# A change to a kernel

A Trainium2 kernel in raw Bass. Each change is traced through the code before it is run; then its result is given, and at the end why.

## The inputs

From the reference program:

~~~python
kernel_name = 'mk_dlrm_tower_d1_rec_r8_ce9ed8'
~~~

The reference program's inputs, by name, type and shape:

~~~text
dense_ctx: float32 [1024, 16]
ids: int32 [1024, 39]
tbl_0: float32 [1250, 16]
tbl_1: float32 [12500, 16]
tbl_2: float32 [12500, 16]
tbl_3: float32 [125000, 16]
tbl_4: float32 [1000, 16]
tbl_5: float32 [1000, 16]
tbl_6: float32 [12500, 16]
tbl_7: float32 [12500, 16]
tbl_8: float32 [125000, 16]
tbl_9: float32 [1000, 16]
tbl_10: float32 [1250, 16]
tbl_11: float32 [1000, 16]
tbl_12: float32 [1000, 16]
tbl_13: float32 [1250, 16]
tbl_14: float32 [125000, 16]
tbl_15: float32 [1250, 16]
tbl_16: float32 [125000, 16]
tbl_17: float32 [1000, 16]
tbl_18: float32 [1000, 16]
tbl_19: float32 [125000, 16]
tbl_20: float32 [12500, 16]
tbl_21: float32 [125000, 16]
tbl_22: float32 [12500, 16]
tbl_23: float32 [12500, 16]
tbl_24: float32 [1250, 16]
tbl_25: float32 [1250, 16]
tbl_26: float32 [12500, 16]
tbl_27: float32 [125000, 16]
tbl_28: float32 [1000, 16]
tbl_29: float32 [125000, 16]
tbl_30: float32 [1250, 16]
tbl_31: float32 [1250, 16]
tbl_32: float32 [125000, 16]
tbl_33: float32 [1250, 16]
tbl_34: float32 [1250, 16]
tbl_35: float32 [12500, 16]
tbl_36: float32 [125000, 16]
tbl_37: float32 [12500, 16]
tbl_38: float32 [12500, 16]
W_top1: float32 [400, 512]
b_top1: float32 [512]
W_top2: float32 [512, 256]
b_top2: float32 [256]
W_top3: float32 [256, 1]
L0_rec_W0: float32 [128, 1521]
L0_rec_b0: float32 [128]
L0_rec_W1: float32 [128, 4992]
L0_rec_b1: float32 [128]
L0_rec_W2: float32 [128, 4992]
L0_rec_b2: float32 [128]
~~~

## The kernel

This version passes the check below.

~~~python
from contextlib import ExitStack
import concourse.bass as bass
from concourse import mybir
P = 128
B, F, D, H = 1024, 39, 16, 128
TILES = B // P
GB = P // D
GPT = P // GB
SHIFTS = (F + 1) // 2
WRAP = F + SHIFTS - 1
SPK = P // F
KR = SPK * F
KT = -(-SHIFTS // SPK)
KLAST = (SHIFTS - (KT - 1) * SPK) * F
QG = 4
QUARTERS = GPT // QG
QC = QG * P
LAYOUTS = SHIFTS + SPK
NDENSE, N1, N2 = 16, 512, 256
SPARE = 64
FJ = F + 1
JC = 4
CHUNKS = -(-F // JC)
DVE_CHUNKS = [1, 4, 6, 9]
ACT_CHUNKS = [0, 2, 3, 5, 7, 8]
DC, AC = len(DVE_CHUNKS), len(ACT_CHUNKS)
ACT_BANKS = 3
SLOTS = 4
STEPS = F - AC * JC
RING = AC - 1
POOL_STEPS = RING - 1
OWN = 2 + JC
PARTS = OWN + JC
PAIR = 2
PPT = GPT // PAIR
ZLEAD, XLEAD = 4, 3
L0_PLACES = [(0, 4), (0, 5), (0, 6), (0, 8), (0, 9), (1, 0), (1, 1)]
X_F_LOADS = [(0, F), (F, 16), (F + 16, WRAP - F - 16)]
XF = 16 * len(X_F_LOADS)
EARLY = 24
GATHER_PLACES = [1, 2, 4]
F32 = mybir.dt.float32
F32R = mybir.dt.float32r
I32 = mybir.dt.int32
ALU = mybir.AluOpType
ACT = mybir.ActivationFunctionType
AX_X = mybir.AxisListType.X
def wait(eng, sem, t, per_tile, n):
    if isinstance(t, int) and t * per_tile + n <= 0:
        return
    eng.wait_ge(sem, t * per_tile + n)
def chunk_j(c):
    start = JC * c - (c > DVE_CHUNKS[-1]) * (CHUNKS * JC - F)
    return range(start, start + JC - (c == DVE_CHUNKS[-1]) * (CHUNKS * JC - F))
def dve_steps(n):
    return n // DC * STEPS + n % DC * JC
def dlrm_cin_kernel(nc, tables, ids, dense_t, w0a, w0b, b0, w1_t, b1, w2_t, b2,
                    wt1, bt1, wt2, bt2, wt3, identity, spreads, row_mask, turned, out):
    ctx = ExitStack()
    with ctx:
        def sb(name, shape, dt=F32):
            return ctx.enter_context(nc.sbuf_tensor(name, shape, dt))
        def pb(name):
            return ctx.enter_context(nc.psum_tensor(name, [P, 512], F32))
        def sem(name):
            return ctx.enter_context(nc.semaphore(name))
        w1_hi = sb("w1_hi", [P, F * H], F32R)
        w1_lo = sb("w1_lo", [P, F * H], F32R)
        w2 = sb("w2", [P, F, H])
        w0_hi = sb("w0_hi", [KR, KT, H], F32R)
        w0_lo = sb("w0_lo", [KR, KT, H], F32R)
        wt1_z = sb("wt1_z", [P, 3, N1])
        wt2_sb = sb("wt2_sb", [P, N1 // P, N2])
        wt3_sb = sb("wt3_sb", [P, N2 // P])
        bt1_sb = sb("bt1_sb", [P, N1 // P])
        bt2_sb = sb("bt2_sb", [P, N2 // P])
        b0_sb = sb("b0_sb", [P, 1])
        b0_16 = sb("b0_16", [P, 1])
        b1_rows = sb("b1_rows", [P, H])
        b2_sb = sb("b2_sb", [P, 1])
        b2_16 = sb("b2_16", [P, 1])
        ident = sb("ident", [P, P])
        mask = sb("mask", [P, GB])
        ids_tile = sb("ids_tile", [P, F], I32)
        emb = sb("emb", [P, WRAP * D])
        x_f = sb("x_f", [P, P, D])
        x_bd = sb("x_bd", [P, GPT, F])
        x_now = sb("x_now", [P, 4, FJ])
        x_same = sb("x_same", [P, 2, QC])
        x_shift = sb("x_shift", [P, 2, KT, QC])
        z = sb("z", [P, KT, P])
        z_hi = sb("z_hi", [P, 2, KT, PAIR * P], F32R)
        z_lo = sb("z_lo", [P, 2, KT, PAIR * P], F32R)
        x1_hi = sb("x1_hi", [P, 4 * P], F32R)
        x1_lo = sb("x1_lo", [P, 4 * P], F32R)
        scaled = sb("scaled", [P, SLOTS, JC * H])
        w0_two = scaled[0:KR, :, :].rearrange("p s n -> p (s n)")[:, 0:2 * KT * H].rearrange(
            "p (a k h) -> p a k h", a=2, k=KT)
        parts = sb("parts", [P, 2, PARTS, H])
        spread = parts[0:WRAP, :, :, :].rearrange("f a p h -> f (a p h)")[:, 0:(KT + 1) * KR].rearrange(
            "f (n r) -> f n r", n=KT + 1)
        x2 = sb("x2", [P, 2, H])
        x_diag = sb("x_diag", [P, 2, GB, FJ])
        g_sb = sb("g_sb", [P, FJ, P])
        w1_raw = g_sb[:, 0:F, :].rearrange("k j h -> k (j h)")
        res0 = sb("res0", [P, P])
        z_top = sb("z_top", [P, 3, P])
        h1 = sb("h1", [P, N1 // P, P])
        h2 = sb("h2", [P, N2 // P, P])
        spare = x_f[SPARE:SPARE + NDENSE, :, :].rearrange("p b d -> p (b d)")
        dense, wt1_dense, y_sb = spare[:, 0:P], spare[:, P:P + N1], spare[0:1, P + N1:P + N1 + P]
        y_act = [pb(f"y_act{n}") for n in range(ACT_BANKS)]
        y_dve = [pb("y_dve0"), pb("y_dve1")]
        cin0_bank = pb("cin0")
        cin0 = cin0_bank[:, 0:PAIR * P]
        g_ps = pb("g_ps")
        misc = pb("misc")
        one_banks = [misc, g_ps, y_act[0], y_act[1]]
        two_banks = [y_act[2], y_dve[0]]
        first_banks = [y_act[2], y_dve[0], y_dve[1], cin0_bank, *one_banks]
        s_ids = sem("ids_loaded")
        s_gather = sem("gathered")
        s_w1 = sem("w1_loaded")
        s_w0 = sem("w0_loaded")
        s_w2 = sem("w2_loaded")
        s_const = sem("consts_loaded")
        s_dense = sem("dense_loaded")
        s_top = sem("top_loaded")
        s_ones = sem("ones_set")
        s_w1hi = sem("w1_hi_made")
        s_w1lo = sem("w1_lo_made")
        s_w0sum = sem("w0_summed")
        s_w0hi = sem("w0_hi_made")
        s_w0lo = sem("w0_lo_made")
        s_zhi = sem("z_hi_made")
        s_zlo = sem("z_lo_made")
        s_bias = sem("biases_made")
        s_x_one = sem("first_x_transposed")
        s_xt = sem("x_transposed")
        s_turned = sem("x_turned_in_dram")
        s_xf = sem("x_f_written")
        s_xbd = sem("x_bd_written")
        s_z = sem("z_made")
        s_now = sem("x_now_made")
        s_wrap = sem("emb_wrapped")
        s_spread = sem("first_quarter_spread")
        s_first_act = sem("first_quarter_written_by_act")
        s_first_dve = sem("first_quarter_written_by_dve")
        s_lay = [sem("x_laid_out_even"), sem("x_laid_out_odd")]
        s_cin0 = sem("cin0_summed")
        s_x1hi = sem("x1_hi_made")
        s_x1lo = sem("x1_lo_made")
        s_res0 = sem("res0_made")
        s_yact = sem("y_for_act")
        s_ydve = sem("y_for_dve")
        s_scaled = sem("scaled")
        s_steps = sem("dve_steps")
        s_pool = sem("pool_steps")
        s_x2 = sem("x2_made")
        s_diag = sem("x_diag_made")
        s_g = sem("g_summed")
        s_gc = sem("g_written")
        s_cin2 = sem("cin2_summed")
        s_ztop0 = sem("z_top0_made")
        s_ztop1 = sem("z_top1_made")
        s_ztop2 = sem("z_top2_made")
        s_h1p = sem("h1_summed")
        s_h1 = sem("h1_made")
        s_h2p = sem("h2_summed")
        s_h2 = sem("h2_made")
        s_yp = sem("y_summed")
        s_y = sem("y_made")
        s_out = sem("y_stored")
        block = ctx.enter_context(nc.Block())
        def first_copy(copy, m, written):
            pair = m % (len(first_banks) // 2)
            cols = slice(m // (len(first_banks) // 2) * PAIR * P, (m // (len(first_banks) // 2) + 1) * PAIR * P)
            bank = first_banks[m][0:KR, :].rearrange("r (k n) -> r k n", k=2)
            if pair == 0:
                copy(x_same[0:KR, 0, cols], bank[:, 0, :])
                ins = copy(x_shift[0:KR, 0, 0, cols], bank[:, 1, :])
            else:
                ins = copy(x_shift[0:KR, 0, 2 * pair - 1:2 * pair + 1, cols], bank)
            ins.then_inc(written, 1)
        def tiles(eng, body):
            body(0, True, False)
            with eng.Fori(1, TILES - 1) as t:
                body(t, False, False)
            body(TILES - 1, False, True)
        @block.sync
        def _(sp):
            def load_ids(t, row=None):
                wait(sp, s_gather, t, 16 * F, 0)
                sp.dma_start(ids_tile[:, :], ids[bass.ds(t * P if row is None else row, P), :]).then_inc(s_ids, 16)
            load_ids(0)
            sp.dma_start(ident[:, :], identity).then_inc(s_const, 16)
            sp.dma_start(mask[:, :], row_mask).then_inc(s_const, 16)
            sp.dma_start(b0_sb[:, :], b0).then_inc(s_const, 16)
            sp.dma_start(b2_sb[:, :], b2).then_inc(s_const, 16)
            sp.dma_start(b1_rows[:, :], bass.AP(b1.tensor, 0, [[0, P], [1, H]])).then_inc(s_const, 16)
            sp.dma_start(spread, spreads).then_inc(s_const, 16)
            sp.dma_start(w0_two[:, 0], w0a).then_inc(s_w0, 16)
            sp.dma_start(w0_two[:, 1], w0b).then_inc(s_w0, 16)
            sp.dma_start(w1_raw, w1_t).then_inc(s_w1, 16)
            sp.dma_start(w2[:, :, :], w2_t).then_inc(s_w2, 16)
            sp.dma_start(wt1_z[:, :, :], wt1[0:3 * H, :].rearrange("(l p) n -> p l n", p=P)).then_inc(s_top, 16)
            sp.dma_start(wt1_dense, wt1[3 * H:3 * H + NDENSE, :]).then_inc(s_top, 16)
            sp.dma_start(wt2_sb[:, :, :], wt2.rearrange("(l p) n -> p l n", p=P)).then_inc(s_top, 16)
            sp.dma_start(wt3_sb[:, :], wt3).then_inc(s_top, 16)
            sp.dma_start(bt1_sb[:, :], bt1).then_inc(s_top, 16)
            sp.dma_start(bt2_sb[:, :], bt2).then_inc(s_top, 16)
            def lay_out(t, q):
                wait(sp, s_z, t, GPT, QG * (q - 1))
                if q == 0:
                    wait(sp, s_xf, t, XF, XF)
                cols = x_f[:, :, :].rearrange("f b d -> f (b d)")[:, q * QC:(q + 1) * QC]
                for k in range(SPK):
                    sp.dma_start(x_same[k * F:(k + 1) * F, q % 2, :], cols[0:F, :]).then_inc(s_lay[q % 2], 16)
                for s in range(SHIFTS):
                    row = s % SPK * F
                    sp.dma_start(x_shift[row:row + F, q % 2, s // SPK, :], cols[s:s + F, :]).then_inc(s_lay[q % 2], 16)
            def x_f_layout(t, ids_row=None):
                wait(sp, s_gather, t, 16 * F, 16 * F)
                sp.dma_start(turned.rearrange("f b d -> b f d"),
                             emb[:, 0:F * D].rearrange("b (f d) -> b f d", d=D)).then_inc(s_turned, 16)
                wait(sp, s_lay[0], t, 16 * LAYOUTS * QUARTERS // 2, -16 * LAYOUTS)
                load_ids(t + 1, ids_row)
                wait(sp, s_turned, t, 16, 0)
                wait(sp, s_lay[1], t, 16 * LAYOUTS * QUARTERS // 2, 0)
                for f0, n in X_F_LOADS:
                    sp.dma_start(x_f[f0:f0 + n, :, :], turned[f0 % F:f0 % F + n, :, :]).then_inc(s_xf, 16)
            def store(t, row=None):
                wait(sp, s_y, t, 1, 1)
                sp.dma_start(out[:, bass.ds(t * P if row is None else row, P)], y_sb).then_inc(s_out, 16)
            def load_dense(t, row=None):
                wait(sp, s_h1p, t, 1, 0)
                sp.dma_start(dense, dense_t[:, bass.ds(t * P if row is None else row, P)]).then_inc(s_dense, 16)
            def body(t, first, last):
                ids_row = out_row = row = None
                if not first and not last:
                    ids_row, out_row, row = sp.snap((t + 2) * P), sp.snap((t - 1) * P), sp.snap(t * P)
                lay_out(t, 2)
                if not first:
                    store(t - 1, out_row)
                lay_out(t, 3)
                load_dense(t, row)
                if not last:
                    x_f_layout(t + 1, ids_row)
                    lay_out(t + 1, 0)
                    lay_out(t + 1, 1)
            load_ids(1)
            sp.wait_ge(s_ones, 2)
            sp.wait_ge(s_xf, XF)
            lay_out(0, 1)
            tiles(sp, body)
            store(TILES - 1)
            sp.wait_ge(s_out, 16 * TILES)
        @block.gpsimd
        def _(pool):
            def gather(t, fields):
                for f in fields:
                    nc.gpsimd.indirect_dma_start(
                        out=emb[:, f * D:(f + 1) * D], out_offset=None, in_=tables[f],
                        in_offset=bass.IndirectOffsetOnAxis(ap=ids_tile[:, f:f + 1], axis=0),
                    ).then_inc(s_gather, 16)
            def gather_waits(t):
                wait(pool, s_ids, t, 16, 16)
                if isinstance(t, int) and t == 1:
                    pool.wait_ge(s_x_one, 4)
                wait(pool, s_turned, t, 16, -16)
            def add(t, n, out_, a, b):
                wait(pool, s_pool, t, GPT * POOL_STEPS, n)
                nc.gpsimd.tensor_tensor(out_, a, b, ALU.add).then_inc(s_pool, 1)
            def body(t, first, last):
                for i in range(GPT):
                    total = parts[:, i % 2, 2:OWN, :].rearrange("p s h -> p (s h)")
                    if i == GPT - EARLY // 3 and not last:
                        gather_waits(t + 2)
                    wait(pool, s_x2, t, GPT, i - 1)
                    for m in range(1, RING):
                        wait(pool, s_scaled, t, GPT * AC, AC * i + m + 1)
                        slot = (RING * i + m) % SLOTS
                        add(t, POOL_STEPS * i + m - 1, total,
                            scaled[:, (slot - 1) % SLOTS, :] if m == 1 else total, scaled[:, slot, :])
                        if m in GATHER_PLACES and not last:
                            n = GATHER_PLACES.index(m)
                            if i < (F - EARLY) // 3:
                                gather(t + 1, [EARLY + 3 * i + n])
                            if i >= GPT - EARLY // 3:
                                gather(t + 2, [3 * (i - GPT + EARLY // 3) + n])
            gather_waits(0)
            gather(0, range(F))
            gather_waits(1)
            gather(1, range(EARLY))
            tiles(pool, body)
        @block.scalar
        def _(act):
            def x_f_copy(a):
                act.wait_ge(s_x_one, a + 1)
                nc.scalar.copy(x_f[0:WRAP, :, 4 * a:4 * a + 4].rearrange("f b d -> f d b"),
                               one_banks[a][0:WRAP, 0:4 * P].rearrange("f (d b) -> f d b", d=4)).then_inc(s_xf, XF // 4)
            def z_high(t, i):
                wait(act, s_cin0, t, PPT, i // PAIR - 1)
                wait(act, s_z, t, GPT, i + 1)
                c = i % PAIR * P
                nc.scalar.copy(z_hi[0:KR, i // PAIR % 2, :, c:c + P], z[0:KR, :, :]).then_inc(s_zhi, 1)
            def x1_high(t, pair):
                wait(act, s_yact, t, GPT * AC, PAIR * AC * (pair - 1))
                wait(act, s_cin0, t, PPT, pair + 1)
                c = pair % 2 * PAIR * P
                nc.scalar.activation(x1_hi[:, c:c + PAIR * P], cin0, ACT.Identity, bias=b0_sb[:, 0:1]).then_inc(s_x1hi, 1)
            def g_copy(t, i):
                wait(act, s_g, t, GPT, i + 1)
                if i == 0:
                    wait(act, s_cin2, t, 1, 0)
                    wait(act, s_ztop1, t, 1, 0)
                nc.scalar.copy(g_sb[:, :, GB * i:GB * i + GB].rearrange("k j b -> k b j"),
                               g_ps[:, 0:GB * FJ].rearrange("k (b j) -> k b j", b=GB)).then_inc(s_gc, 1)
            def scale(t, i, m):
                c = ACT_CHUNKS[m]
                wait(act, s_yact, t, GPT * AC, AC * i + m + 1)
                if m < RING:
                    q = RING * i + m - SLOTS
                    n = POOL_STEPS * (q // RING) + max(q % RING - 1, 0) + 1
                    wait(act, s_pool, t, GPT * POOL_STEPS, n)
                    to = scaled[:, (RING * i + m) % SLOTS, :]
                else:
                    wait(act, s_x2, t, GPT, i - 1)
                    to = parts[:, i % 2, OWN:PARTS, :].rearrange("p s h -> p (s h)")
                for k, j in enumerate(chunk_j(c)):
                    ins = nc.scalar.activation(to[:, k * H:(k + 1) * H],
                                               y_act[(AC * i + m) % ACT_BANKS][:, k * H:(k + 1) * H], ACT.Copy,
                                               scale=x_now[:, i % 4, j:j + 1])
                ins.then_inc(s_scaled, 1)
            def res1_copy(t):
                wait(act, s_gc, t, GPT, GPT)
                wait(act, s_h1p, t, 1, 0)
                nc.scalar.copy(z_top[:, 1, :], g_sb[:, F, :]).then_inc(s_ztop1, 1)
            def res2_copy(t):
                wait(act, s_cin2, t, 1, 1)
                nc.scalar.activation(z_top[:, 2, :], misc[:, 0:P], ACT.Identity, bias=b2_16[:, 0:1]).then_inc(s_ztop2, 1)
            def relu1(t):
                wait(act, s_h1p, t, 1, 1)
                wait(act, s_h2p, t, 1, 0)
                for m in range(N1 // P):
                    ins = nc.scalar.activation(h1[:, m, :], misc[:, m * P:(m + 1) * P], ACT.Relu, bias=bt1_sb[:, m:m + 1])
                ins.then_inc(s_h1, 1)
            def relu2(t):
                wait(act, s_h2p, t, 1, 1)
                wait(act, s_yp, t, 1, 0)
                for m in range(N2 // P):
                    ins = nc.scalar.activation(h2[:, m, :], misc[:, m * P:(m + 1) * P], ACT.Relu, bias=bt2_sb[:, m:m + 1])
                ins.then_inc(s_h2, 1)
            def y_copy(t):
                wait(act, s_yp, t, 1, 1)
                wait(act, s_out, t, 16, 0)
                nc.scalar.copy(y_sb, misc[0:1, 0:P]).then_inc(s_y, 1)
            def body(t, first, last):
                for i in range(GPT):
                    wait(act, s_now, t, GPT, i + 1)
                    for m in range(AC):
                        scale(t, i, m)
                        if m == 1 and i % PAIR == PAIR - 1 and not (last and i + 1 >= GPT):
                            x1_high(t, (i + 1) // PAIR)
                        if m == 2:
                            if i > 1:
                                g_copy(t, i - 2)
                            elif not first:
                                g_copy(t - 1, GPT - 2 + i)
                        if m == 3 and not (last and i + ZLEAD >= GPT):
                            z_high(t, i + ZLEAD)
                    if not first:
                        if i == 1:
                            res1_copy(t - 1)
                            res2_copy(t - 1)
                        if i == 2:
                            relu1(t - 1)
                        if i == 3:
                            relu2(t - 1)
                        if i == 4:
                            y_copy(t - 1)
            act.wait_ge(s_w0sum, 1)
            nc.scalar.copy(w0_hi[:, :, :], w0_two[:, 0]).then_inc(s_w0hi, 1)
            act.wait_ge(s_w1, 16)
            nc.scalar.copy(w1_hi[:, :], w1_raw).then_inc(s_w1hi, 1)
            for a in range(4):
                x_f_copy(a)
            act.wait_ge(s_const, 16 * 6)
            for i in range(0, ZLEAD, PAIR):
                for m in range(2 * i, 2 * i + 2 * PAIR, 2):
                    act.wait_ge(s_spread, m + 1)
                    first_copy(nc.scalar.copy, m, s_first_act)
                z_high(0, i)
                if i == PAIR:
                    x1_high(0, 0)
                z_high(0, i + 1)
            act.wait_ge(s_top, 16 * 6)
            act.wait_ge(s_bias, 2)
            act.wait_ge(s_w1lo, 1)
            act.wait_ge(s_w0lo, 1)
            tiles(act, body)
            g_copy(TILES - 1, GPT - 2)
            g_copy(TILES - 1, GPT - 1)
            res1_copy(TILES - 1)
            res2_copy(TILES - 1)
            relu1(TILES - 1)
            relu2(TILES - 1)
            y_copy(TILES - 1)
        @block.vector
        def _(dve):
            def x_bd_copy(t, half, bank=misc):
                wait(dve, s_xt, t, 2, 1 + half)
                g0 = half * GPT // 2
                wait(dve, s_now, t, GPT, g0 - GPT // 2)
                src = bank[:, 0:GPT // 2 * F].rearrange("p (g f) -> p g f", f=F)
                nc.vector.tensor_copy(x_bd[:, g0:g0 + GPT // 2, :], src).then_inc(s_xbd, 1)
            def wrap():
                dve.wait_ge(s_gather, 16 * F)
                nc.vector.tensor_copy(emb[:, F * D:WRAP * D], emb[:, 0:(WRAP - F) * D]).then_inc(s_wrap, 1)
            def products(t, i):
                q = i // QG
                wait(dve, s_lay[q % 2], t, 16 * LAYOUTS * QUARTERS // 2, 16 * LAYOUTS * (q // 2 + q % 2))
                wait(dve, s_zhi, t, GPT, i)
                wait(dve, s_zlo, t, GPT, i)
                cols = slice(i % QG * P, (i % QG + 1) * P)
                nc.vector.tensor_tensor(z[0:KR, :, :], x_same[0:KR, q % 2, cols].unsqueeze(1).broadcast_to([KR, KT, P]),
                                        x_shift[0:KR, q % 2, :, cols], ALU.mult).then_inc(s_z, 1)
            def z_low(t, i):
                wait(dve, s_cin0, t, PPT, i // PAIR - 1)
                wait(dve, s_zhi, t, GPT, i + 1)
                pair, c = i // PAIR % 2, i % PAIR * P
                nc.vector.tensor_tensor(z_lo[0:KR, pair, :, c:c + P], z[0:KR, :, :],
                                        z_hi[0:KR, pair, :, c:c + P].bitcast(F32), ALU.subtract).then_inc(s_zlo, 1)
            def x_now_copy(t, i):
                g = i % GPT
                wait(dve, s_xbd, t, 2, 2 * (i // GPT) + (1 if g < GPT // 2 else 2))
                wait(dve, s_scaled, t, GPT * AC, AC * (i - 3))
                wait(dve, s_steps, t, GPT * STEPS, STEPS * (i - 3))
                wait(dve, s_diag, t, GPT, i - 3)
                nc.vector.tensor_copy(x_now[:, i % 4, 0:F], x_bd[:, g, 0:F]).then_inc(s_now, 1)
            def res0_sum(t, pair):
                if pair % PPT == 0:
                    wait(dve, s_ztop0, t, 1, pair // PPT)
                wait(dve, s_x1hi, t, PPT, pair + 1)
                b = pair % PPT * PAIR * GB
                nc.vector.tensor_reduce(res0[:, b:b + PAIR * GB], cin0.rearrange("h (b d) -> h b d", d=D),
                                        AX_X, ALU.add).then_inc(s_res0, 1)
            def x1_low(t, pair):
                wait(dve, s_x1hi, t, PPT, pair + 1)
                wait(dve, s_yact, t, GPT * AC, PAIR * AC * (pair - 1))
                c = pair % 2 * PAIR * P
                nc.vector.scalar_tensor_tensor(out=x1_lo[:, c:c + PAIR * P], in0=cin0, scalar=b0_sb[:, 0:1],
                                               in1=x1_hi[:, c:c + PAIR * P].bitcast(F32), op0=ALU.add,
                                               op1=ALU.subtract).then_inc(s_x1lo, 1)
            def multiply_add(t, i, m):
                wait(dve, s_ydve, t, GPT * DC, DC * i + m + 1)
                bank = y_dve[(DC * i + m) % 2]
                for k, j in enumerate(chunk_j(DVE_CHUNKS[m])):
                    n = JC * m + k
                    acc = parts[:, i % 2, n % 2, :]
                    y = bank[:, k * H:(k + 1) * H]
                    x = x_now[:, i % 4, j:j + 1]
                    wait(dve, s_steps, t, GPT * STEPS, STEPS * i + n - 1)
                    if n == 0:
                        wait(dve, s_x2, t, GPT, i - 1)
                    if n == 1:
                        ins = nc.vector.tensor_scalar(acc, y, x, None, ALU.mult)
                    else:
                        ins = nc.vector.scalar_tensor_tensor(out=acc, in0=y, scalar=x,
                                                             in1=b1_rows[:, :] if n == 0 else acc,
                                                             op0=ALU.mult, op1=ALU.add)
                    ins.then_inc(s_steps, 1)
            def x2_sum(t, i):
                wait(dve, s_scaled, t, GPT * AC, AC * (i + 1))
                wait(dve, s_pool, t, GPT * POOL_STEPS, POOL_STEPS * (i + 1))
                wait(dve, s_steps, t, GPT * STEPS, STEPS * (i + 1))
                wait(dve, s_g, t, GPT, i - 1)
                nc.vector.tensor_reduce(x2[:, i % 2, :], parts[:, i % 2, :, :].rearrange("p s h -> p h s"), AX_X,
                                        ALU.add).then_inc(s_x2, 1)
            def x_diagonal(t, i):
                wait(dve, s_g, t, GPT, i - 1)
                nc.vector.tensor_tensor(x_diag[:, i % 2, :, :], mask[:, :].unsqueeze(2).broadcast_to([P, GB, FJ]),
                                        x_now[:, i % 4, :].unsqueeze(1).broadcast_to([P, GB, FJ]),
                                        ALU.mult).then_inc(s_diag, 1)
            def body(t, first, last):
                for i in range(GPT):
                    wait(dve, s_now, t, GPT, i + 1)
                    multiply_add(t, i, 0)
                    if not (last and i + ZLEAD >= GPT):
                        products(t, i + ZLEAD)
                    multiply_add(t, i, 1)
                    if i % PAIR == PAIR - 1 and not (last and i + 1 >= GPT):
                        x1_low(t, (i + 1) // PAIR)
                    x_diagonal(t, i)
                    multiply_add(t, i, 2)
                    if i > 0:
                        x2_sum(t, i - 1)
                    elif not first:
                        x2_sum(t - 1, GPT - 1)
                    if i == GPT - 1:
                        wait(dve, s_res0, t, PPT, PPT)
                        wait(dve, s_h1p, t, 1, 0)
                        nc.vector.tensor_scalar(z_top[:, 0, :], res0[:, :], b0_16[:, 0:1], None,
                                                ALU.add).then_inc(s_ztop0, 1)
                    if i % PAIR == PAIR - 1 and not (last and i + 1 >= GPT):
                        res0_sum(t, (i + 1) // PAIR)
                    multiply_add(t, i, 3)
                    if not (last and i + ZLEAD >= GPT):
                        z_low(t, i + ZLEAD)
                    if not (last and i + XLEAD >= GPT):
                        x_now_copy(t, i + XLEAD)
                    if not last and i in (11, 13):
                        x_bd_copy(t + 1, int(i == 13))
            nc.vector.memset(x_now[:, :, F:FJ], 1.0).then_inc(s_ones, 1)
            nc.vector.memset(x_shift[:, :, KT - 1, :], 0.0).then_inc(s_ones, 1)
            dve.wait_ge(s_const, 16 * 6)
            nc.vector.tensor_scalar(b0_16[:, :], b0_sb[:, :], float(D), None, ALU.mult).then_inc(s_bias, 1)
            nc.vector.tensor_scalar(b2_16[:, :], b2_sb[:, :], float(D), None, ALU.mult).then_inc(s_bias, 1)
            dve.wait_ge(s_w0, 32)
            nc.vector.tensor_tensor(w0_two[:, 0], w0_two[:, 0], w0_two[:, 1], ALU.add).then_inc(s_w0sum, 1)
            dve.wait_ge(s_w0hi, 1)
            nc.vector.tensor_tensor(w0_lo[:, :, :], w0_two[:, 0], w0_hi[:, :, :].bitcast(F32),
                                    ALU.subtract).then_inc(s_w0lo, 1)
            dve.wait_ge(s_w1hi, 1)
            nc.vector.tensor_tensor(w1_lo[:, :], w1_raw, w1_hi[:, :].bitcast(F32),
                                    ALU.subtract).then_inc(s_w1lo, 1)
            wrap()
            for i in range(0, ZLEAD, PAIR):
                for m in range(2 * i + 1, 2 * i + 2 * PAIR, 2):
                    dve.wait_ge(s_spread, m + 1)
                    first_copy(nc.vector.tensor_copy, m, s_first_dve)
                dve.wait_ge(s_first_act, i + PAIR)
                dve.wait_ge(s_first_dve, i + PAIR)
                products(0, i)
                z_low(0, i)
                if i == PAIR:
                    x1_low(0, 0)
                    res0_sum(0, 0)
                products(0, i + 1)
                z_low(0, i + 1)
                if i == 0:
                    for half in range(2):
                        x_bd_copy(0, half, two_banks[half])
                    for n in range(XLEAD):
                        x_now_copy(0, n)
            dve.wait_ge(s_bias, 2)
            dve.wait_ge(s_ones, 2)
            tiles(dve, body)
            x2_sum(TILES - 1, GPT - 1)
        @block.tensor
        def _(pe):
            def x_two_waits(t, half):
                wait(pe, s_xf, t, XF, XF)
                if half == 0:
                    wait(pe, s_y, t, 1, -1)
                if half == 1:
                    wait(pe, s_xbd, t, 2, 1)
            def x_stage_one(a):
                for k in range(4):
                    d = 4 * a + k
                    ins = nc.tensor.transpose(one_banks[a][0:WRAP, k * P:(k + 1) * P],
                                              emb[:, :].rearrange("p (f d) -> p f d", d=D)[:, :, d], ident[:, :])
                ins.then_inc(s_x_one, 1)
            def x_stage_two(t, half, bank=misc):
                for k in range(GPT // 2):
                    g = half * GPT // 2 + k
                    ins = nc.tensor.transpose(bank[:, k * F:(k + 1) * F], x_f[0:F, GB * g:GB * g + GB, :],
                                              ident[0:F, 0:F])
                ins.then_inc(s_xt, 1)
            def first_fill(m):
                pair, half = m % (len(first_banks) // 2), m // (len(first_banks) // 2)
                b = slice(half * PAIR * GB, (half + 1) * PAIR * GB)
                for k in range(2):
                    ins = nc.tensor.matmul(first_banks[m][0:KR, k * PAIR * P:(k + 1) * PAIR * P],
                                           spread[:, 2 * pair + k, :], x_f[0:WRAP, b, :], start=True, stop=True)
                ins.then_inc(s_spread, 1)
            def layer0(t, pair, k):
                if k == 0:
                    wait(pe, s_zlo, t, GPT, PAIR * pair + PAIR)
                    wait(pe, s_x1lo, t, PPT, pair)
                    wait(pe, s_res0, t, PPT, pair)
                rows = KR if k < KT - 1 else KLAST
                for n, (w, x) in enumerate(((w0_hi, z_hi), (w0_lo, z_hi), (w0_hi, z_lo))):
                    ins = nc.tensor.matmul(cin0, w[0:rows, k, :], x[0:rows, pair % 2, k, :],
                                           start=(k == 0 and n == 0), stop=(k == KT - 1 and n == 2))
                if k == KT - 1:
                    ins.then_inc(s_cin0, 1)
            def layer1_chunk(t, i, c):
                if c == 0:
                    wait(pe, s_x1lo, t, PPT, i // PAIR + 1)
                if c in ACT_CHUNKS:
                    n = AC * i + ACT_CHUNKS.index(c)
                    bank, ready = y_act[n % ACT_BANKS], s_yact
                    wait(pe, s_scaled, t, GPT * AC, n + 1 - ACT_BANKS)
                else:
                    n = DC * i + DVE_CHUNKS.index(c)
                    bank, ready = y_dve[n % 2], s_ydve
                    wait(pe, s_steps, t, GPT * STEPS, dve_steps(n - 1))
                lo, hi = chunk_j(c)[0] * H, (chunk_j(c)[-1] + 1) * H
                for p, (x, w) in enumerate(((x1_hi, w1_hi), (x1_hi, w1_lo), (x1_lo, w1_hi))):
                    ins = nc.tensor.matmul(bank[:, 0:hi - lo], x[:, i % 4 * P:(i % 4 + 1) * P], w[:, lo:hi], start=(p == 0), stop=(p == 2))
                ins.then_inc(ready, 1)
            def g_matmul(t, i):
                wait(pe, s_x2, t, GPT, i + 1)
                wait(pe, s_gc, t, GPT, i)
                nc.tensor.matmul(g_ps[:, 0:GB * FJ], x2[:, i % 2, :], x_diag[:, i % 2, :, :],
                                 start=True, stop=True).then_inc(s_g, 1)
            def layer2(t, js, last=False):
                for j in js:
                    if j == 0:
                        wait(pe, s_gc, t, GPT, GPT)
                        wait(pe, s_y, t, 1, 0)
                        wait(pe, s_xbd, t, 2, 2 if last else 4)
                    ins = nc.tensor.matmul(misc[:, 0:P], w2[:, j, :], g_sb[:, j, :], start=(j == 0), stop=(j == F - 1))
                    if j == F - 1:
                        ins.then_inc(s_cin2, 1)
            def top1(t, m):
                if m == 0:
                    wait(pe, s_dense, t, 16, 16)
                    wait(pe, s_ztop0, t, 1, 1)
                    wait(pe, s_ztop1, t, 1, 1)
                    wait(pe, s_ztop2, t, 1, 1)
                for k in range(3):
                    nc.tensor.matmul(misc[:, m * P:(m + 1) * P], wt1_z[:, k, m * P:(m + 1) * P], z_top[:, k, :],
                                     start=(k == 0), stop=False)
                ins = nc.tensor.matmul(misc[:, m * P:(m + 1) * P], wt1_dense[:, m * P:(m + 1) * P],
                                       dense, start=False, stop=True)
                if m == N1 // P - 1:
                    ins.then_inc(s_h1p, 1)
            def top2(t, m):
                wait(pe, s_h1, t, 1, 1)
                for k in range(N1 // P):
                    ins = nc.tensor.matmul(misc[:, m * P:(m + 1) * P], wt2_sb[:, k, m * P:(m + 1) * P], h1[:, k, :],
                                           start=(k == 0), stop=(k == N1 // P - 1))
                if m == N2 // P - 1:
                    ins.then_inc(s_h2p, 1)
            def top3(t):
                wait(pe, s_h2, t, 1, 1)
                for k in range(N2 // P):
                    ins = nc.tensor.matmul(misc[0:1, 0:P], wt3_sb[:, k:k + 1], h2[:, k, :],
                                           start=(k == 0), stop=(k == N2 // P - 1))
                ins.then_inc(s_yp, 1)
            def body(t, first, last):
                for i in range(GPT):
                    for c in range(CHUNKS):
                        if not last and i in (11, 13) and c == 6:
                            x_two_waits(t + 1, int(i == 13))
                        layer1_chunk(t, i, c)
                        if (i % PAIR, c) in L0_PLACES and not (last and i + PAIR >= GPT):
                            layer0(t, i // PAIR + 1, L0_PLACES.index((i % PAIR, c)))
                        if c == 2:
                            if i > 1:
                                g_matmul(t, i - 2)
                            elif not first:
                                g_matmul(t - 1, GPT - 2 + i)
                        if not first:
                            if i == 1 and c >= 6:
                                layer2(t - 1, range(10 * (c - 6), min(10 * (c - 6) + 10, F)))
                            if i == 2 and c in (4, 5, 6, 8):
                                top1(t - 1, (4, 5, 6, 8).index(c))
                            if i == 3 and c in (5, 6):
                                top2(t - 1, c - 5)
                            if i == 4 and c == 5:
                                top3(t - 1)
                        if not last:
                            if i in (11, 13) and c == 6:
                                x_stage_two(t + 1, int(i == 13))
            pe.wait_ge(s_const, 16 * 6)
            pe.wait_ge(s_gather, 16 * F)
            pe.wait_ge(s_wrap, 1)
            for a in range(4):
                x_stage_one(a)
            pe.wait_ge(s_xf, XF)
            for m in range(len(first_banks)):
                first_fill(m)
            pe.wait_ge(s_first_act, 1)
            pe.wait_ge(s_first_dve, 1)
            for half in range(2):
                x_stage_two(0, half, two_banks[half])
            pe.wait_ge(s_w0lo, 1)
            pe.wait_ge(s_first_dve, 2)
            for k in range(KT):
                layer0(0, 0, k)
            pe.wait_ge(s_first_act, len(first_banks) // 2)
            pe.wait_ge(s_first_dve, len(first_banks) // 2)
            pe.wait_ge(s_xbd, 2)
            pe.wait_ge(s_w1lo, 1)
            pe.wait_ge(s_w2, 16)
            pe.wait_ge(s_top, 16 * 6)
            tiles(pe, body)
            g_matmul(TILES - 1, GPT - 2)
            g_matmul(TILES - 1, GPT - 1)
            layer2(TILES - 1, range(F), last=True)
            for m in range(N1 // P):
                top1(TILES - 1, m)
            for m in range(N2 // P):
                top2(TILES - 1, m)
            top3(TILES - 1)
def kernel(**inputs):
    import numpy as np
    import concourse.bacc as bacc
    from concourse.bass_utils import run_bass_kernel_spmd
    nc = bacc.Bacc("TRN2", target_bir_lowering=False, num_devices=1)
    a = {k: np.asarray(v) for k, v in inputs.items()}
    w0 = np.concatenate([a["L0_rec_W0"], np.zeros((H, 1), np.float32)], axis=1)
    zero = F * F
    i1 = np.tile(np.arange(F), SHIFTS)
    i2 = (i1 + np.repeat(np.arange(SHIFTS), F)) % F
    order_a, order_b = np.full(KT * KR, zero), np.full(KT * KR, zero)
    order_a[:len(i1)] = i1 * F + i2
    order_b[:len(i1)] = np.where(i1 == i2, zero, i2 * F + i1)
    spreads = np.zeros((WRAP, KT + 1, KR), np.float32)
    spreads[i1[:KR], 0, np.arange(KR)] = 1
    for shift in range(SHIFTS):
        for i in range(F):
            spreads[i + shift, 1 + shift // SPK, shift % SPK * F + i] = 1
    def pair_rows(order):
        return np.ascontiguousarray(w0[:, order].T.reshape(KT, KR, H).transpose(1, 0, 2))
    def by_k(w):
        return w.reshape(H, F, H).transpose(2, 1, 0)
    arrays = {f"tbl_{f}": a[f"tbl_{f}"] for f in range(F)}
    arrays |= {
        "ids": np.concatenate([a["ids"], a["ids"][:P]]),
        "dense_t": a["dense_ctx"].T,
        "w0a": pair_rows(order_a), "w0b": pair_rows(order_b), "b0": a["L0_rec_b0"].reshape(H, 1),
        "w1_t": by_k(a["L0_rec_W1"]).reshape(H, F * H), "b1": a["L0_rec_b1"],
        "w2_t": by_k(a["L0_rec_W2"]), "b2": a["L0_rec_b2"].reshape(H, 1),
        "wt1": a["W_top1"], "bt1": a["b_top1"].reshape(N1 // P, P).T,
        "wt2": a["W_top2"], "bt2": a["b_top2"].reshape(N2 // P, P).T,
        "wt3": a["W_top3"].reshape(N2 // P, P).T,
        "identity": np.eye(P, dtype=np.float32),
        "spreads": spreads,
        "row_mask": np.repeat(np.eye(GB, dtype=np.float32), D, axis=0),
    }
    arrays = {f"in_{k}": np.ascontiguousarray(v) for k, v in arrays.items()}
    args = [nc.dram_tensor(k, v.shape, mybir.dt.from_np(v.dtype), kind="ExternalInput").ap() for k, v in arrays.items()]
    out = nc.dram_tensor("out_y", (1, B), F32, kind="ExternalOutput").ap()
    turned = nc.dram_tensor("turned", (F, P, D), F32, kind="Internal").ap()
    dlrm_cin_kernel(nc, args[:F], *args[F:], turned, out)
    r = run_bass_kernel_spmd(nc, [arrays], core_ids=[0])
    return r.results[0]["out_y"].reshape(B, 1)
~~~

## The check

Each version is built for the chip and then run in the instruction-level simulator with its race detector on. The run must end, and the outputs must be finite and agree with the reference within bounds. A version can fail by a data race, a semaphore race, a deadlock, NaN or inf, wrong values, a read of memory that it has not written, or a refusal by the build. The simulator fills memory that was never written with NaN and refuses most reads of bytes that still belong to an earlier tile.

## Change 1, to the kernel above

~~~diff
--- before.py
+++ after.py
@@ -34,7 +34,7 @@
 PAIR = 2
 PPT = GPT // PAIR
 ZLEAD, XLEAD = 4, 3
-L0_PLACES = [(0, 4), (0, 5), (0, 6), (0, 8), (0, 9), (1, 0), (1, 1)]
+L0_PLACES = [(0, 5), (0, 6), (0, 7), (0, 8), (0, 9), (1, 0), (1, 1)]
 X_F_LOADS = [(0, F), (F, 16), (F + 16, WRAP - F - 16)]
 XF = 16 * len(X_F_LOADS)
 EARLY = 24
@@ -96,6 +96,7 @@
         scaled = sb("scaled", [P, SLOTS, JC * H])
         w0_two = scaled[0:KR, :, :].rearrange("p s n -> p (s n)")[:, 0:2 * KT * H].rearrange(
             "p (a k h) -> p a k h", a=2, k=KT)
+        z_first = scaled[:, :, :].rearrange("p s n -> p (s n)")[:, 0:KT * P].rearrange("p (k n) -> p k n", k=KT)
         parts = sb("parts", [P, 2, PARTS, H])
         spread = parts[0:WRAP, :, :, :].rearrange("f a p h -> f (a p h)")[:, 0:(KT + 1) * KR].rearrange(
             "f (n r) -> f n r", n=KT + 1)
@@ -299,7 +300,7 @@
                 act.wait_ge(s_x_one, a + 1)
                 nc.scalar.copy(x_f[0:WRAP, :, 4 * a:4 * a + 4].rearrange("f b d -> f d b"),
                                one_banks[a][0:WRAP, 0:4 * P].rearrange("f (d b) -> f d b", d=4)).then_inc(s_xf, XF // 4)
-            def z_high(t, i):
+            def z_high(t, i, z=z):
                 wait(act, s_cin0, t, PPT, i // PAIR - 1)
                 wait(act, s_z, t, GPT, i + 1)
                 c = i % PAIR * P
@@ -393,7 +394,7 @@
                 z_high(0, i)
                 if i == PAIR:
                     x1_high(0, 0)
-                z_high(0, i + 1)
+                z_high(0, i + 1, z_first)
             act.wait_ge(s_top, 16 * 6)
             act.wait_ge(s_bias, 2)
             act.wait_ge(s_w1lo, 1)
@@ -417,15 +418,16 @@
             def wrap():
                 dve.wait_ge(s_gather, 16 * F)
                 nc.vector.tensor_copy(emb[:, F * D:WRAP * D], emb[:, 0:(WRAP - F) * D]).then_inc(s_wrap, 1)
-            def products(t, i):
+            def products(t, i, z=z):
                 q = i // QG
                 wait(dve, s_lay[q % 2], t, 16 * LAYOUTS * QUARTERS // 2, 16 * LAYOUTS * (q // 2 + q % 2))
-                wait(dve, s_zhi, t, GPT, i)
-                wait(dve, s_zlo, t, GPT, i)
+                if z is not z_first:
+                    wait(dve, s_zhi, t, GPT, i)
+                    wait(dve, s_zlo, t, GPT, i)
                 cols = slice(i % QG * P, (i % QG + 1) * P)
                 nc.vector.tensor_tensor(z[0:KR, :, :], x_same[0:KR, q % 2, cols].unsqueeze(1).broadcast_to([KR, KT, P]),
                                         x_shift[0:KR, q % 2, :, cols], ALU.mult).then_inc(s_z, 1)
-            def z_low(t, i):
+            def z_low(t, i, z=z):
                 wait(dve, s_cin0, t, PPT, i // PAIR - 1)
                 wait(dve, s_zhi, t, GPT, i + 1)
                 pair, c = i // PAIR % 2, i % PAIR * P
@@ -532,17 +534,19 @@
                 dve.wait_ge(s_first_act, i + PAIR)
                 dve.wait_ge(s_first_dve, i + PAIR)
                 products(0, i)
+                if i == PAIR:
+                    dve.wait_ge(s_zhi, PAIR)
+                    dve.wait_ge(s_zlo, PAIR)
+                products(0, i + 1, z_first)
                 z_low(0, i)
                 if i == PAIR:
                     x1_low(0, 0)
                     res0_sum(0, 0)
-                products(0, i + 1)
-                z_low(0, i + 1)
-                if i == 0:
                     for half in range(2):
                         x_bd_copy(0, half, two_banks[half])
                     for n in range(XLEAD):
                         x_now_copy(0, n)
+                z_low(0, i + 1, z_first)
             dve.wait_ge(s_bias, 2)
             dve.wait_ge(s_ones, 2)
             tiles(dve, body)
@@ -673,14 +677,13 @@
             pe.wait_ge(s_xf, XF)
             for m in range(len(first_banks)):
                 first_fill(m)
-            pe.wait_ge(s_first_act, 1)
-            pe.wait_ge(s_first_dve, 1)
-            for half in range(2):
-                x_stage_two(0, half, two_banks[half])
             pe.wait_ge(s_w0lo, 1)
             pe.wait_ge(s_first_dve, 2)
             for k in range(KT):
                 layer0(0, 0, k)
+            pe.wait_ge(s_first_act, 1)
+            for half in range(2):
+                x_stage_two(0, half, two_banks[half])
             pe.wait_ge(s_first_act, len(first_banks) // 2)
             pe.wait_ge(s_first_dve, len(first_banks) // 2)
             pe.wait_ge(s_xbd, 2)
~~~

### Trace

1. The hunks, in the diff's order:
- `L0_PLACES`: layer 0 of the next pair moves from chunks 4, 5, 6, 8, 9 to 5, 6, 7, 8, 9 of even steps. The two places in odd steps stay. It touches the `cin0` bank and the waits on `s_zlo`, `s_x1lo`, `s_res0`.
- `z_first`: a view of `scaled`, columns 0 to `KT * P` = 896 of the 2048 floats per partition.
- `z_high`: gains an argument `z=z`.
- ACT prologue: `z_high(0, i + 1, z_first)`.
- `products` and `z_low` gain `z=z`. `products` drops its two waits when given `z_first`.
- DVE prologue: both products come ahead of the z_lows. Waits on `s_zhi` and `s_zlo` at 2 are added for i = 2. The `x_bd_copy` and `x_now_copy` block moves from i = 0 to i = 2, ahead of the last `z_low`.
- PE prologue: `layer0(0, 0, k)` goes ahead of `x_stage_two`, and `wait_ge(s_first_dve, 1)` is dropped.

2. L0_PLACES. There are seven entries, as `KT` = ceil(20/3) = 7, and all are visited in order (chunk 5..9 of step 0, then 0, 1 of step 1). `L0_PLACES.index` gives k = 0..6. k = 0 at (0, 5) waits `s_zlo` at 4 for t = 0, pair 1. The `s_cin0` increment stays at (1, 1). `x1_high` on odd steps comes after chunk 2's scale, so it still follows. Closed.

3. Bytes of the view. Slots of `scaled` are `JC * H` = 512 floats. `z_first` covers slot 0 wholly and slot 1 up to column 384. `w0_two[:, 0]` covers exactly the same 896 floats in partitions 0..116; `w0_two[:, 1]` starts at 896. No SBUF is added. The operands are fp32 SBUF tensors, partitions from 0, legal for both engines, and their shape [117, 7, 128] equals that of `z`.

4. Does the first write of `z_first` hit `w0_two` while it is still read? The last readers are ACT's copy to `w0_hi`, for which DVE has `dve.wait_ge(s_w0hi, 1)`, and DVE's own `w0_lo` subtraction. The write `products(0, 1, z_first)` comes after `dve.wait_ge(s_first_dve, i + PAIR)` = 2, raised by later DVE copies. The Trainium skill's Vector page describes a strict FIFO whose next op waits for the pipe to empty, so those increments follow the subtraction's end. Closed by that wait.

5. Counting the prologue, i = 0. DVE: `products(0, 0)` makes `s_z` 1, `products(0, 1, z_first)` makes it 2. `z_low(0, 0)` waits `s_zhi` 1, `z_low(0, 1, z_first)` waits `s_zhi` 2. ACT: `z_high(0, 0)` waits `s_z` 1, and `z_high(0, 1, z_first)` waits 2 and reads `z_first`. The names agree on both engines. `s_zlo` ends at 2.

6. i = 2. DVE copies banks 5 and 7; ACT copies banks 4 and 6 before `z_high(0, 2)`, so `s_first_act` reaches 4. `products(0, 2)` waits `s_zhi` 2 and `s_zlo` 2, which cover the readers of both `z` and `z_first`. The added waits repeat them. `products(0, 3, z_first)` then writes the view safely. `z_low(0, 2)` waits `s_zhi` 3.

7. Is there a cycle now? ACT after `z_high(0, 2)` runs `x1_high(0, 0)`, which waits `s_cin0` 1. PE gives it after `layer0(0, 0, k)`, whose needs are `s_w0lo` 1, `s_first_dve` 2 and `s_zlo` 2, all met from the i = 0 trip. DVE's `x1_low(0, 0)` then waits `s_x1hi` 1; `x_bd_copy` waits `s_xt` 1 and 2, which PE raises after layer 0 and `s_first_act` 1. No cycle.

8. PE banks. `cin0_bank` is `first_banks[3]`, read by DVE's m = 3 copy, the second DVE copy; `s_first_dve` 2 covers it. `two_banks` are `first_banks[0]` and `[1]`, read by ACT m = 0 and DVE m = 1; `s_first_act` 1 and the earlier `s_first_dve` 2 cover them. The dropped wait of 1 is implied by 2. Layer 1 reuses those banks after `pe.wait_ge(s_xbd, 2)`. Closed.

9. Who next writes the bytes of `z_first`? ACT, in `scale(0, 0, 0)`: `to = scaled[:, (RING * i + m) % SLOTS, :]` is slot 0. Its last reader in the prologue is DVE's `z_low(0, 3, z_first)`, which the diff puts last, after `x_now_copy(0, n)`. Question: does any wait of that scale imply `s_zlo` 4?

10. The waits on ACT's path. After `z_high(0, 3)`: `s_top` 96, `s_bias` 2, `s_w1lo` 1, `s_w0lo` 1, all unrelated or early. Then `wait(act, s_now, t, GPT, i + 1)` asks for 1, raised by `x_now_copy(0, 0)`, which stands before `z_low(0, 3)` in DVE's queue. In `scale`, `s_yact` is asked for 1. The pool wait has q = -4, q // 5 = -1, q % 5 = 1, n = -4 + 0 + 1 = -3, so `wait` returns without emitting anything.

11. What does `s_yact` 1 imply? `layer1_chunk(0, 0, 0)` waits `s_x1lo` 1; its `s_scaled` threshold is 0 + 1 - 3, skipped. `x1_low(0, 0)` stands before `z_low(0, 3)` too. PE's last prologue waits before it are `s_first_act` 4, `s_first_dve` 4, `s_xbd` 2, `s_w1lo`, `s_w2`, `s_top`. `s_xbd` 2 comes from `x_bd_copy(0, 1)`, again before the `z_low`. The first PE wait on `s_zlo` 4 is in `layer0(0, 1, 0)` at (0, 5), after chunks 0, 2, 3 and 5. So nothing reaches `s_zlo` 4.

12. Chunk 2 is the same case: `scale(0, 0, 1)` writes slot 1 after `s_yact` 2, a chunk issued before (0, 5). It overlaps the view's columns 512..895. Its pool wait has q = -3, n = -4 + 1 + 1 = -2, also skipped.

13. Can the two meet in time? After `x_bd_copy(0, 1)` DVE runs three small copies and then a subtraction over 896 fp32 elements per partition, a two-tensor fp32 op at one element per cycle of 0.96 GHz, near 1 µs. PE after the same event runs three 512-column matmuls, then ACT writes slot 0. The windows lie close, and no semaphore keeps them apart. The reverse edge does not exist either: `z_low(0, 3)` waits only on `s_zhi` 4, ACT's `z_high(0, 3)`.

14. Remaining reader: `z_high(0, 3, z_first)` reads the view on ACT ahead of `scale`, and no wait between the two implies `s_zhi` 4 either. The pool reads `scaled` only after `s_scaled`, so it sees data from `scale`. In the main loop `products`, `z_high` and `z_low` all use the default `z`; `products(0, 4)` waits `s_zlo` 4 and `s_zhi` 4, closing `z`.

15. Forecast. The counts end without deadlock, the layer 0 and bank reorderings hold, and the view's first overwrite of `w0_two` is ordered. The view's end of life is not: DVE's read in `z_low(0, 3, z_first)` and ACT's write in `scale(0, 0, 0)` to slot 0 of `scaled` have no ordering either way. The race detector should report it on `scaled`; wrong values would be only its possible consequence. Expected: a data race.

Verdict before the run: it fails with a data race (chance of passing: 6 in 100).

### Result

The version failed with a data race.

~~~text
RaceCondition: Single-core race (core 0)
WRITE(scaled) without proper synchronization with prior op READ(scaled) which is DVE instruction #27, but this WRITE is only synchronized with DVE instructions through #24.
Prior Instruction I-4401 : DVE TensorTensor wait:S[z_hi_made]>=4 out=[dt.float32r@z_lo_set+1920:[[3584, 117], [256, 7], [1, 128]]] in=[dt.float32@scaled_set:[[2048, 117], [1, 896]], dt.float32@z_hi_set+1920:[[3584, 117], [256, 7], [1, 128]]] op=AluOpType.subtract  update:S[z_lo_made]++1
Current Instruction I-1820 : ACT Activation wait:S[y_for_act]>=1 out=[dt.float32@scaled_set:[[2048, 128], [1, 128]]] in=[dt.float32@y_act0_set:[[512, 128], [1, 128]], 0, dt.float32@x_now_set:[[160, 128], [1, 1]], 0] func=ActivationFunctionType.Copy 
~~~

## Trying a fix

Steps 9 to 11 found this: DVE instruction #27, I-4401, is `z_low(0, 3, z_first)` reading columns 0 to 895; I-1820 is `scale(0, 0, 0)` writing slot 0 after `y_for_act` 1. ACT is ordered only through DVE #24. Step 12's slot 1 needs the same cure.

~~~diff
--- before.py
+++ after.py
@@ -400,4 +400,5 @@
             act.wait_ge(s_w1lo, 1)
             act.wait_ge(s_w0lo, 1)
+            act.wait_ge(s_zlo, ZLEAD)
             tiles(act, body)
             g_copy(TILES - 1, GPT - 2)
~~~

`s_zlo` at 4 means that `z_low(0, 3, z_first)` has ended before ACT writes slot 0 or slot 1. No cycle arises: that subtraction needs `s_zhi` 4, raised by ACT before the new wait. The fifth `s_zlo` increment needs `s_zhi` 5, raised after it, so the count is not raced. No memory is added. The remaining risk is a hidden fault in the moved prologue or `L0_PLACES`; the recounted banks and waits make that small. Chance of passing: 93 in 100.

The patched version passed the check.

The pass confirms that the missing order was the only fault the check found; the patched version was not run on a chip. The patch cures it and keeps every hunk, giving up only the overlap of DVE's last prologue subtraction with ACT's first scaling. Putting `z_low(0, i + 1, z_first)` ahead of the `x_now_copy` loop would let `s_now` 1 carry the order; that version was not run. No run tested `L0_PLACES` alone.

## Why change 1 failed

A semaphore wait orders a write only behind what its increments imply; this rests on the code and the message. In the kernel before the change the prologue put only `w0_two` in `scaled`, and `act.wait_ge(s_w0lo, 1)` covered its last read.

A chip's engines also synchronise only by semaphores, so ACT may overwrite bytes `z_low` still needs; that damage is not run.

The trace in hindsight. Steps 9 to 11 decided it and hold. Step 4 is false in its support: "The Trainium skill's Vector page describes a strict FIFO whose next op waits for the pipe to empty". That page adds that a next op that is not held starts earlier, and that the DRAIN is no visibility fence; strict FIFO is stated on the PSUM page. The conclusion of step 4 drew no complaint in either run. Step 12's second overlap, slot 1, is not named by the message; in the patched version the one wait stands before both writes.

To carry over. When a temporary is placed in a buffer that later code writes, take its last reader on each engine, the writer's own included, and check that the next writer comes after that read by waits its engine has really emitted (for a read on its own engine an explicit drain serves too); with an integer `t`, a threshold at or below zero emits no wait.
